# A change to a kernel

A Trainium2 kernel in Tile for eight cores. Each change is traced through the code before it is run; then its result is given, and at the end why.

## The inputs

From the reference program:

~~~python
kernel_name = 'mk_prb_d1_jaxref_r8_5d4ddb'
_drawn_inputs = setup_float32
def setup_float32(seed: int=0):
    np.random.seed(seed)
    _w = jnp.asarray
    def _L0_attn_setup():
        import jax, jax.numpy as jnp
        import numpy as np
        B, S, D = (2, 256, 128)
        H, DH = (16, 64)
        SCALE = DH ** (-0.5)
        key = jax.random.key(0)
        ks = jax.random.split(key, 5)
        def w(k, shape):
            return jax.random.normal(k, shape, dtype=jnp.float32) * 0.02
        return {'x': jax.random.normal(ks[0], (B, S, D), dtype=jnp.float32), 'Wq': w(ks[1], (D, H * DH)), 'Wk': w(ks[2], (D, H * DH)), 'Wv': w(ks[3], (D, H * DH)), 'Wo': w(ks[4], (H * DH, D)), 'bo': jnp.zeros((D,), dtype=jnp.float32)}
    _L0_attn_in = _L0_attn_setup()
    def _L0_ffn_setup():
        import jax, jax.numpy as jnp
        import numpy as np
        B, T, D, E = (4, 128, 128, 8)
        HD = 4 * D
        key = jax.random.key(0)
        k1, k2, k3, k4 = jax.random.split(key, 4)
        std = 0.5 * D ** (-0.5)
        bound = 3.0 ** 0.5 * std
        x = jax.random.normal(k1, (B, T, D), dtype=jnp.float32)
        router_w = jax.random.normal(k2, (E, D), dtype=jnp.float32) * 0.02
        expert_fc = jax.random.uniform(k3, (E, D, HD), dtype=jnp.float32, minval=-bound, maxval=bound)
        expert_proj = jax.random.normal(k4, (E, D, HD), dtype=jnp.float32) * 0.02
        return {'x': x, 'router_w': router_w, 'expert_fc': expert_fc, 'expert_proj': expert_proj}
    _L0_ffn_in = _L0_ffn_setup()
    _d = {'L0_attn_x': _L0_attn_in['x'], 'L0_attn_Wq': _L0_attn_in['Wq'], 'L0_attn_Wk': _L0_attn_in['Wk'], 'L0_attn_Wv': _L0_attn_in['Wv'], 'L0_attn_Wo': _L0_attn_in['Wo'], 'L0_attn_bo': _L0_attn_in['bo'], 'L0_ffn_router_w': _L0_ffn_in['router_w'], 'L0_ffn_expert_fc': _L0_ffn_in['expert_fc'], 'L0_ffn_expert_proj': _L0_ffn_in['expert_proj']}
    _x0 = _d['L0_attn_x']
    _d['L0_attn_x'] = jax.random.normal(jax.random.fold_in(jax.random.key(0), 1), (1, 2048, 128), dtype=_x0.dtype)
    del _x0
    return _d
def setup_float32(seed=0):
    import zlib
    import numpy as np
    out = dict(_drawn_inputs(seed))
    spreads = {'L0_attn_bo': (0.0, 0.316)}
    factors = {'L0_attn_Wq': 8.0, 'L0_attn_Wk': 8.0, 'L0_attn_Wv': 8.0, 'L0_attn_Wo': 8.0}
    for name, (base, spread) in spreads.items():
        noise = np.random.default_rng([zlib.crc32(name.encode()), seed]).standard_normal(out[name].shape)
        drawn = base * np.exp(spread * noise) if base else spread * noise
        out[name] = jnp.asarray(drawn.astype(out[name].dtype))
    for name, factor in factors.items():
        out[name] = (out[name] * factor).astype(out[name].dtype)
    return out
def setup_inputs():
    return {k: jnp.asarray(v).astype(jnp.bfloat16) for k, v in setup_float32(0).items()}
~~~

## The kernel

This version passes the check below.

~~~python
from contextlib import ExitStack
import concourse.bass as bass
from concourse import mybir
from concourse.masks import make_identity
BF = mybir.dt.bfloat16
F32 = mybir.dt.float32
ALU = mybir.AluOpType
ACTF = mybir.ActivationFunctionType
AX = mybir.AxisListType
ENG = mybir.EngineType
CORES = ("core_a", "core_b", "hbm")
GROUP = [list(range(8))]
LIMIT = 64.0
def input_shard_spec():
    return {
        "L0_attn_x": (None, CORES, None),
        "L0_attn_Wq": (None, CORES),
        "L0_attn_Wk": (None, CORES),
        "L0_attn_Wv": (None, CORES),
        "L0_ffn_expert_proj": (CORES, None, None),
    }
def sync_dep(tc, later, earlier, why):
    tc.add_manual_dep(later.ins, earlier.ins.name,
                      mybir.DependencyInfo(mybir.DependencyClass.Sync, mybir.DependencyReason.DATA), reason=why)
def kernel(tc, ins, outs):
    nc = tc.nc
    out = outs[0]
    x, wq, wk, wv = (ins["L0_attn_" + n] for n in ("x", "Wq", "Wk", "Wv"))
    wo, bo = ins["L0_attn_Wo"], ins["L0_attn_bo"]
    rw, fc, proj = (ins["L0_ffn_" + n] for n in ("router_w", "expert_fc", "expert_proj"))
    with tc.sbuf_pool(name="const", bufs=1) as cp, tc.sbuf_pool(name="work", bufs=2) as wp, \
            tc.sbuf_pool(name="pp", bufs=9) as pp, \
            tc.psum_pool(name="ps", bufs=2) as ps, tc.psum_pool(name="pb", bufs=2) as pb, tc.psum_pool(name="pa", bufs=1) as pa, \
            tc.manual_schedule(engines={ENG.PE, ENG.Activation, ENG.DVE, ENG.SP, ENG.Pool}), ExitStack() as stack:
        def C(shape, dt, name):
            return cp.tile(shape, dt, name=name)
        def S():
            return ps.tile([128, 2, 512], F32, name="S", tag="S")
        def B(dt=F32):
            return pb.tile([128, 512 if dt == F32 else 1024], dt, name="B", tag="B")
        exchange = []
        def post(key, last, dst, src, **pattern):
            cc, sems, shared = exchange[-1]
            if key not in shared:
                shared[key] = [next(sems), 0, []]
            entry = shared[key]
            entry[1] += cc.remote_dma_broadcast_einops(dst, src, remote_sem=entry[0], **pattern)
            entry[2].append(dst)
            if last:
                cc.wait_inc(entry[0], entry[1], acquire=entry[2])
        def gather(key, dst, src, last=True):
            post(key, last, dst, src, repeat="R p f -> S p R f")
        def alltoall(key, dst, src, last=True):
            post(key, last, dst, src, rearrange="R p S f -> S p R f")
        xt = [C([128, 128], BF, f"xt{t}") for t in range(2)]
        wk_s, wq_s, wv_s = C([128, 128], BF, "wk_s"), C([128, 128], BF, "wq_s"), C([128, 128], BF, "wv_s")
        nc.sync.dma_start(out=xt[0][:], in_=x[0, 0:128])
        nc.gpsimd.dma_start(out=wk_s[:], in_=wk[:, :])
        nc.sync.dma_start(out=xt[1][:], in_=x[0, 128:256])
        nc.sync.dma_start(out=wq_s[:], in_=wq[:, :])
        nc.sync.dma_start(out=wv_s[:], in_=wv[:, :])
        rw_s = C([8, 128], BF, "rw_s")
        nc.sync.dma_start(out=rw_s[:], in_=rw[:, :])
        pj_s = C([128, 512], BF, "pj_s")
        nc.sync.dma_start(out=pj_s[:], in_=proj[0])
        eps = C([128, 1], F32, "eps")
        nc.vector.memset(eps[:], 1e-5)
        warm = wp.tile([128, 1], F32, name="warm")
        nc.scalar.activation(warm[:], eps[:], ACTF.Sqrt)
        acc = [pa.tile([128, 512], F32, name=f"acc{i}") for i in range(2)]
        zero = C([128, 512], BF, "zero")
        nc.vector.memset(zero[:], 0.0)
        def spin(n, w=512):
            for _ in range(n):
                nc.tensor.matmul(acc[1][:, 0:w], lhsT=zero[:, 0:128], rhs=zero[:, 0:w], start=True, stop=True)
        spin(6)
        ident = C([128, 128], BF, "ident")
        make_identity(nc, ident[:])
        ones = C([128, 128], BF, "ones")
        nc.gpsimd.memset(ones[:], 1.0)
        iota8 = C([128, 8], F32, "iota8")
        nc.gpsimd.iota(iota8[:], pattern=[[1, 8]], base=0, channel_multiplier=0,
                       allow_small_or_imprecise_dtypes=True)
        v1 = C([128, 16, 2, 65], BF, "v1")
        nc.gpsimd.memset(v1[:, :, :, 64:65], 1.0)
        xall = [C([128, 8, 32 * nb], BF, f"xall{g}") for g, nb in enumerate((1, 3, 4))]
        pjt = C([128, 8, 512], BF, "pjt")
        kT = C([128, 2048], BF, "kT")
        qT = C([128, 8, 256], BF, "qT")
        otr = [C([128, 8, 128], BF, f"otr{t}") for t in range(2)]
        yall = [C([128, 8, 128], BF, f"yall{t}") for t in range(2)]
        accf = C([128, 2, 128], F32, "accf")
        og = [C([128, 8, 64 if u else 128], BF, f"og{u}") for u in range(3)]
        rest = C([128, 2, 8, 32], BF, "rest")
        ksq, qsq = C([128, 2048], BF, "ksq"), C([128, 2048], BF, "qsq")
        big = C([128, 4], BF, "big")
        y7 = [C([128, 128], BF, f"y7{u}") for u in range(3)]
        bigs = C([128, 8, 4], BF, "bigs")
        heads = C([128, 2], BF, "heads")
        unsafe = C([1, 1], mybir.dt.int32, "unsafe")
        mask = C([128, 2, 8], F32, "mask")
        xown = C([128, 2, 128], BF, "xown")
        shared = xall + [pjt, otr[0], otr[1], yall[0], yall[1], og[0], og[1], og[2], rest, bigs]
        cc = stack.enter_context(tc.collective(replica_groups=GROUP, shared_outs=[t[:] for t in shared], sems=7))
        exchange.append((cc, iter(cc.sems), {}))
        mvs, sds, xtp, evac = [], [], [], []
        raw = ps.tile([128, 2, 1024], BF, name="raw", tag="S")
        for t in range(2):
            nc.tensor.transpose(raw[:, 0, t * 128:(t + 1) * 128], xt[t][:], ident[:])
        for t in range(2):
            st = wp.tile([128, 6], F32, name="st")
            mv = C([128, 2], F32, f"mv{t}")
            nc.vector.bn_stats(out=st[:], in_=xt[t][:])
            nc.vector.bn_aggr(out=mv[:], in_=st[:])
            sd = wp.tile([128, 1], F32, name="sd")
            nc.scalar.activation(sd[:], mv[:, 1:2], ACTF.Sqrt, bias=eps[:])
            sds.append(sd)
            mvs.append(mv)
        xfirst = C([128, 32], BF, "xfirst")
        for t in range(2):
            xn = wp.tile([128, 128], BF, name="xn")
            rstd = wp.tile([128, 1], F32, name="rstd")
            nc.vector.reciprocal(rstd[:], sds[t][:])
            nc.vector.tensor_scalar(out=xn[:], in0=xt[t][:], scalar1=mvs[t][:, 0:1], scalar2=rstd[:],
                                    op0=ALU.subtract, op1=ALU.mult)
            xtp.append(B(BF))
            if t == 0:
                nc.tensor.transpose(xtp[0][:, 0:32], xn[0:32], ident[0:32, 0:32])
                nc.tensor.transpose(raw[:, 1, 0:128], xn[:], ident[:])
            else:
                nc.tensor.transpose(xtp[1][:, 0:128], xn[:], ident[:])
        nc.vector.tensor_copy(xfirst[:], xtp[0][:, 0:32])
        evac.append(nc.vector.tensor_copy(xown[:, 0], raw[:, 1, 0:128]))
        nc.tensor.transpose(raw[:, 0, 256:264], rw_s[:], ident[0:8, 0:8])
        evac.append(nc.vector.tensor_copy(xown[:, 1], xtp[1][:, 0:128]))
        nc.scalar.activation(warm[:], eps[:], ACTF.Exp)
        xraw = C([128, 264], BF, "xraw")
        nc.vector.tensor_copy(xraw[:], raw[:, 0, 0:264])
        bo_b = C([128, 128], BF, "bo_b")
        wo_s = C([128, 8, 128], BF, "wo_s")
        fc_s = [C([128, 2, 512], BF, f"fc_s{i}") for i in range(4)]
        for c in range(4):
            nc.tensor.matmul(acc[0][:, c * 128:(c + 1) * 128], lhsT=pj_s[:, c * 128:(c + 1) * 128], rhs=ident[:],
                             start=(c == 0), stop=True, skip_group_check=True)
        pjo = C([128, 512], BF, "pjo")
        gather("x0", xall[0][:], xfirst[:])
        gather("x1", xall[1][:], xown[:, 0, 32:128])
        gather("x2", xall[2][:], xown[:, 1])
        late = [nc.sync.dma_start(out=fc_s[i][:], in_=fc[2 * i:2 * i + 2].rearrange("e d h -> d e h")) for i in range(4)]
        late.append(nc.gpsimd.dma_start(out=bo_b[:], in_=bo[:].unsqueeze(0).broadcast_to([128, 128])))
        late.append(nc.sync.dma_start(out=wo_s[:], in_=wo.rearrange("(r p) d -> p r d", p=128)))
        for d in late:
            sync_dep(tc, d, evac[1], "the exchange of the tokens goes first on the DMA engines")
        nc.gpsimd.memset(heads[:], 0.0)
        nc.gpsimd.memset(heads[0:64, 0:1], 1.0)
        nc.gpsimd.memset(heads[64:128, 1:2], 1.0)
        lgs = C([128, 3, 8], F32, "lgs")
        def routing_mm():
            lg = B()
            for t in range(3):
                nc.tensor.matmul(lg[:, t * 8:t * 8 + 8], lhsT=xraw[:, t * 128:(t + 1) * 128] if t < 2 else ones[:],
                                 rhs=xraw[:, 256:264], start=(t == 0), stop=True, skip_group_check=True)
            nc.vector.tensor_copy(lgs[:].rearrange("p t e -> p (t e)"), lg[:, 0:24])
        mx8 = C([128, 2, 8], F32, "mx8")
        ix8 = C([128, 2, 8], mybir.dt.uint32, "ix8")
        ixf = C([128, 2], F32, "ixf")
        off = C([128, 2, 8], F32, "off")
        def routing_mean():
            for t in range(2):
                nc.gpsimd.tensor_scalar(out=off[:, t], in0=lgs[:, 2], scalar1=mvs[t][:, 0:1], scalar2=None, op0=ALU.mult)
            nc.gpsimd.tensor_tensor(lgs[:, 0:2], lgs[:, 0:2], off[:], op=ALU.subtract)
        def routing():
            for t in range(2):
                nc.vector.max(out=mx8[:, t], in_=lgs[:, t])
                nc.vector.max_index(out=ix8[:, t], in_max=mx8[:, t], in_values=lgs[:, t])
        def masks():
            nc.gpsimd.tensor_copy(ixf[:], ix8[:, :, 0])
            for t in range(2):
                nc.gpsimd.tensor_scalar(out=mask[:, t], in0=iota8[:], scalar1=ixf[:, t:t + 1], scalar2=None,
                                        op0=ALU.is_equal)
        def residual_start():
            for t in range(2):
                nc.gpsimd.tensor_tensor(accf[:, t], xt[t][:], bo_b[:], op=ALU.add)
        def square(dst, src):
            nc.gpsimd.tensor_tensor(dst, src, src, op=ALU.mult)
        def block(b):
            g, i = (0, 0) if b < 1 else (1, b - 1) if b < 4 else (2, b - 4)
            return xall[g][:, :, 32 * i:32 * i + 32]
        def keys(k, nk):
            g, i = (0, k) if k < 2 else (1, k - 2) if k < 8 else (2, k - 8)
            return xall[g][:].rearrange("p r f -> p (r f)")[:, i * 128:(i + nk) * 128]
        def q_mm(dst, j):
            nc.tensor.matmul(dst, lhsT=wq_s[:], rhs=block(j),
                             start=True, stop=True, skip_group_check=True)
        def q_one(j):
            s = B()
            q_mm(s[:, 0:256], j)
            nc.vector.tensor_copy(qT[:, j], s[:, 0:256])
        def q_two(j):
            s = B()
            q_mm(s[:, 0:256], j)
            q_mm(s[:, 256:512], j + 1)
            nc.vector.tensor_copy(qT[:, j:j + 2].rearrange("p j q -> p (j q)"), s[:])
        def k_mm(dst, k0, nk):
            nc.tensor.matmul(dst, lhsT=wk_s[:], rhs=keys(k0, nk), start=True, stop=True, skip_group_check=True)
        def k_copy(src, k0, nk):
            nc.vector.tensor_copy(kT[:, k0 * 128:(k0 + nk) * 128], src)
        def k_four(s, k0):
            k_mm(s[:], k0, 4)
            k_copy(s[:], k0, 4)
        def v_four(s, k0):
            for i in range(4):
                k = k0 + i
                nc.tensor.matmul(s[:, i * 128:(i + 1) * 128], lhsT=keys(k, 1), rhs=wv_s[:],
                                 start=(i == 0), stop=True, skip_group_check=True)
            nc.vector.tensor_copy(v1[:, k0:k0 + 4, :, 0:64], s[:].rearrange("p (k h d) -> p k h d", k=4, h=2))
        LAST = [(0, 128, 4 * i, 4) for i in range(4)] + [(q, 64, k, 8) for q in (128, 192) for k in (0, 8)]
        sS, pS = {}, {}
        def QK(n):
            j, kk = n // 8, n % 8
            s = sS[n] = S()
            q0, nq, k0, ni = (0, 256, 2 * kk, 2) if j < 7 else LAST[kk]
            for i in range(ni):
                k = k0 + i
                for h in range(2):
                    hs = slice(64 * h, 64 * h + 64)
                    nc.tensor.matmul(s[:, h, i * nq:(i + 1) * nq], lhsT=kT[hs, k * 128:(k + 1) * 128],
                                     rhs=qT[hs, j, q0:q0 + nq], start=(i == 0), stop=True, skip_group_check=True)
        def EXP(n):
            p = pS[n] = pp.tile([128, 2, 512], BF, name="p")
            nc.scalar.activation(p[:], sS.pop(n)[:], ACTF.Exp, scale=0.125)
        def PV(n):
            j, kk = n // 8, n % 8
            p = pS.pop(n)
            if j == 7:
                q0, nq, k0, ni = LAST[kk]
                for i in range(ni):
                    k = k0 + i
                    for h in range(2):
                        if nq == 128:
                            o, start = acc[0][:, h * 65:h * 65 + 65], k == 0 and h == 0
                        else:
                            o, start = acc[q0 == 128][64 * h:64 * h + 64, 0:65], k == 0
                        nc.tensor.matmul(o, lhsT=p[:, h, i * nq:(i + 1) * nq], rhs=v1[:, k, h, :], start=start, stop=(k == 15),
                                         skip_group_check=True)
                return
            for i in range(2):
                k = kk * 2 + i
                for h in range(2):
                    for u in range(2):
                        c = (h * 2 + u) * 65
                        for rb in range(2):
                            rs = slice(64 * rb, 64 * rb + 64)
                            nc.tensor.matmul(acc[rb][:, c:c + 65],
                                             lhsT=p[rs, h, i * 256 + u * 128:i * 256 + (u + 1) * 128],
                                             rhs=v1[rs, k, h, :],
                                             start=(k == 0 and h == 0 and u == 0), stop=(k == 15),
                                             skip_group_check=True)
        ons = {}
        def normalise(j):
            on = ons[j] = wp.tile([128, 2, 2, 64], BF, name="on")
            rl = wp.tile([128, 4, 1], F32, name="rl")
            half = wp.tile([128, 260], F32, name="half")
            nc.vector.tensor_copy(half[:], acc[0][:, 0:260])
            osum = wp.tile([128, 4, 65], F32, name="osum")
            nc.vector.tensor_tensor(osum[:].rearrange("p a b -> p (a b)"), acc[1][:, 0:260], half[:], op=ALU.add)
            nc.vector.reciprocal(rl[:], osum[:, :, 64:65])
            nc.vector.tensor_tensor(on[:].rearrange("p u h d -> p h u d"),
                                    osum[:, :, 0:64].rearrange("p (h u) d -> p h u d", h=2),
                                    rl[:].rearrange("p (h u) o -> p h u o", h=2).broadcast_to([128, 2, 2, 64]),
                                    op=ALU.mult)
        def normalise_last(u):
            if u == 0:
                on = wp.tile([128, 2, 64], BF, name="on7")
                rl = wp.tile([128, 2, 1], F32, name="rl7")
                src = acc[0][:, 0:130].rearrange("p (h d) -> p h d", d=65)
                nc.vector.reciprocal(rl[:], src[:, :, 64:65])
                nc.vector.tensor_tensor(on[:], src[:, :, 0:64], rl[:].broadcast_to([128, 2, 64]), op=ALU.mult)
            else:
                on = wp.tile([128, 64], BF, name="on8")
                rl = wp.tile([128, 1], F32, name="rl8")
                nc.vector.reciprocal(rl[:], acc[u == 1][:, 64:65])
                nc.vector.tensor_scalar(out=on[:], in0=acc[u == 1][:, 0:64], scalar1=rl[:], scalar2=None, op0=ALU.mult)
            ons[u] = on[:]
        def turn(on):
            s = B()
            nc.tensor.matmul(s[:, 0:128], lhsT=on.rearrange("p h d -> p (h d)"), rhs=ident[:], start=True, stop=True)
            ot = wp.tile([128, 128], BF, name="ot7")
            nc.vector.tensor_copy(ot[:], s[:, 0:128])
            return ot
        def send_last(u):
            on = ons.pop(u)
            if u == 0:
                gather("og0", og[0][:], turn(on)[:])
                return
            s = B()
            for h in range(2):
                hs = slice(64 * h, 64 * h + 64)
                nc.tensor.matmul(s[hs, 0:64], lhsT=on[hs], rhs=ident[hs, hs], start=True, stop=True, skip_group_check=True)
            ot = wp.tile([128, 64], BF, name="ot8")
            nc.vector.tensor_copy(ot[:], s[:, 0:64])
            gather(f"og{u}", og[u][:], ot[:])
        hl = C([128, 2, 128], BF, "hl")
        def split():
            nc.vector.tensor_copy(hl[:, 0], accf[:, 1])
            nc.vector.tensor_tensor(hl[:, 1], accf[:, 1], hl[:, 0], op=ALU.subtract)
        def residual():
            s = B()
            for i in range(2):
                nc.tensor.matmul(s[:, 32 * i:32 * i + 32], lhsT=hl[:, i], rhs=ident[:, 96:128], start=(i == 0), stop=True,
                                 skip_group_check=True)
            rt = wp.tile([128, 64], BF, name="rt")
            nc.vector.tensor_copy(rt[:], s[:, 0:64])
            for i in range(2):
                gather("rest", rest[:, i], rt[:, 32 * i:32 * i + 32], last=(i == 1))
        ys = {}
        PIECES = ((0, 4), (4, 6), (6, 8))
        def output_last(u, r0=0, r1=8):
            if r0 == 0:
                ys[u] = acc[1] if u == 0 else ps.tile([128, 1024 if u == 2 else 512], F32, name="So", tag="S")
            s = ys[u]
            lo, hi = PIECES[u]
            n = 32 * (hi - lo)
            parts = ((slice(0, n), 0, slice(0, 128)),) if u < 2 else \
                ((slice(0, 64), 0, slice(0, 64)), (slice(64, 128), 512, slice(64, 128)))
            for i in range(2 if r0 == 0 else 0):
                for rows, at0, cols in parts:
                    nc.tensor.matmul(s[rows, at0:at0 + cols.stop - cols.start], lhsT=rest[:, i, lo:hi].rearrange("p r f -> p (r f)"),
                                     rhs=ident[:, cols], start=(i == 0), stop=False, skip_group_check=True)
            for r in range(r0, r1):
                for rows, at0, cols in parts:
                    nc.tensor.matmul(s[rows, at0:at0 + cols.stop - cols.start], lhsT=og[u][:, r], rhs=wo_s[:, r, cols],
                                     start=False, stop=(r == 7), skip_group_check=True)
        def store_last(u):
            lo, hi = PIECES[u]
            s, y = ys.pop(u), y7[u]
            to = out[0].rearrange("(r t p) d -> r t p d", t=2, p=128)[lo:hi, 1, 96:128]
            if u < 2:
                n = 32 * (hi - lo)
                nc.vector.tensor_copy(y[0:n], s[0:n, 0:128])
                (nc.sync, nc.gpsimd)[u].dma_start(out=to, in_=y[0:n])
            else:
                left = nc.vector.tensor_copy(y[0:64, 0:64], s[0:64, 0:64])
                right = nc.scalar.copy(y[0:64, 64:128], s[64:128, 512:576])
                tc.declare_no_dep(right.ins, left.ins, reason="the two halves of the columns are apart")
                d = nc.sync.dma_start(out=to, in_=y[0:64])
                for half in (left, right):
                    sync_dep(tc, d, half, "the store takes both halves")
        def norms(src, c):
            s = B()
            for i in range(16):
                nc.tensor.matmul(s[:, 2 * i:2 * i + 2], lhsT=src[:, i * 128:(i + 1) * 128], rhs=heads[:],
                                 start=(i == 0), stop=True, skip_group_check=True)
            nc.vector.tensor_reduce(out=big[:, c:c + 2], in_=s[:, 0:32].rearrange("p (i h) -> p h i", h=2), axis=AX.X, op=ALU.max)
        top = C([32, 1], BF, "top")
        def norms_max():
            s = B()
            nc.tensor.matmul(s[0:32, 0:128], lhsT=bigs[:].rearrange("p r c -> p (r c)"), rhs=ident[:], start=True, stop=True)
            nc.vector.tensor_reduce(out=top[:], in_=s[0:32, 0:128], axis=AX.X, op=ALU.max)
        def norms_flag():
            s = B()
            nc.tensor.matmul(s[0:1, 0:32], lhsT=top[:], rhs=ident[0:32, 0:32], start=True, stop=True)
            tops = wp.tile([1, 8, 4], F32, name="tops")
            nc.vector.tensor_copy(tops[:].rearrange("p r c -> p (r c)"), s[0:1, 0:32])
            nc.vector.tensor_tensor(tops[:, :, 0:2], tops[:, :, 0:2], tops[:, :, 2:4], op=ALU.mult)
            most = wp.tile([1, 1], F32, name="most")
            nc.vector.tensor_reduce(out=most[:], in_=tops[:, :, 0:2], axis=AX.XY, op=ALU.max)
            nc.vector.tensor_scalar(out=unsafe[:], in0=most[:], scalar1=float((8 * LIMIT) ** 2), scalar2=None, op0=ALU.is_gt)
        onall = C([128, 32, 64], BF, "onall")
        headf = C([128, 2], F32, "headf")
        def guarded():
            nc.vector.tensor_copy(headf[:], heads[:])
            with tc.For_i(0, 2) as h:
                mine = wp.tile([128, 1], F32, name="mine")
                nc.vector.tensor_copy(mine[:], headf[:, bass.ds(h, 1)])
                vh = wp.tile([128, 16, 64], BF, name="vh")
                nc.vector.tensor_copy(vh[:].rearrange("p k d -> p k () d"), v1[:, :, bass.ds(h, 1), 0:64])
                with tc.For_i(0, 16) as i:
                    qc = wp.tile([128, 128], BF, name="qc")
                    nc.vector.tensor_scalar(out=qc[:], in0=qT[:].rearrange("p j q -> p (j q)")[:, bass.ds(i * 128, 128)],
                                            scalar1=mine[:], scalar2=None, op0=ALU.mult)
                    ss = [S(), S()]
                    for c in range(4):
                        nc.tensor.matmul(ss[c // 2][:, c % 2], lhsT=qc[:], rhs=kT[:, c * 512:(c + 1) * 512], start=True, stop=True)
                    mx = wp.tile([128, 2], F32, name="mx")
                    for c in range(2):
                        nc.vector.tensor_reduce(out=mx[:, c:c + 1], in_=ss[c][:].rearrange("p b f -> p (b f)"), axis=AX.X, op=ALU.max)
                    nm = wp.tile([128, 1], F32, name="nm")
                    nc.vector.tensor_tensor(nm[:], mx[:, 0:1], mx[:, 1:2], op=ALU.max)
                    nc.vector.tensor_scalar_mul(nm[:], nm[:], -0.125)
                    pg = wp.tile([128, 2, 1024], BF, name="pg")
                    ls = wp.tile([128, 2], F32, name="ls")
                    for c in range(2):
                        nc.scalar.activation(pg[:, c], ss[c][:].rearrange("p b f -> p (b f)"), ACTF.Exp, bias=nm[:],
                                             scale=0.125, accum_out=ls[:, c:c + 1])
                    rg = wp.tile([128, 1], F32, name="rg")
                    nc.vector.tensor_tensor(rg[:], ls[:, 0:1], ls[:, 1:2], op=ALU.add)
                    nc.vector.reciprocal(rg[:], rg[:])
                    pt = wp.tile([128, 16, 128], BF, name="pt")
                    for c in range(2):
                        tp = B(BF)
                        for k in range(8):
                            nc.tensor.transpose(tp[:, k * 128:(k + 1) * 128], pg[:, c, k * 128:(k + 1) * 128], ident[:])
                        nc.vector.tensor_copy(pt[:, 8 * c:8 * c + 8].rearrange("p c f -> p (c f)"), tp[:])
                    for k in range(16):
                        nc.tensor.matmul(acc[0][:, 0:64], lhsT=pt[:, k], rhs=vh[:, k], start=(k == 0), stop=(k == 15))
                    nc.vector.tensor_scalar(out=onall[:, bass.ds(i * 2 + h, 1)].rearrange("p o d -> p (o d)"), in0=acc[0][:, 0:64],
                                            scalar1=rg[:], scalar2=None, op0=ALU.mult)
        hqs, hrs = {}, {}
        def expert_h(e, b):
            s = B()
            for c in range(2):
                nc.tensor.matmul(s[:, c * 256:(c + 1) * 256],
                                 lhsT=fc_s[e // 2][:, e % 2, (2 * b + c) * 128:(2 * b + c + 1) * 128],
                                 rhs=xown[:].rearrange("p t f -> p (t f)"), start=(c == 0), stop=True, skip_group_check=True)
            hr = pp.tile([128, 512], BF, name="hr", bufs=4)
            nc.vector.tensor_scalar_max(hr[:], s[:], 0.0)
            if b == 0:
                hqs[e] = wp.tile([128, 4, 256], BF, name="hq")
            nc.gpsimd.tensor_tensor(hqs[e][:, 2 * b:2 * b + 2].rearrange("p c f -> p (c f)"), hr[:], hr[:], op=ALU.mult)
        def expert_o(e):
            s = B()
            hq = hqs.pop(e)
            for t in range(2):
                for c in range(4):
                    nc.tensor.matmul(s[:, t * 128:(t + 1) * 128], lhsT=hq[:, c, t * 128:(t + 1) * 128],
                                     rhs=pjt[:, e, c * 128:(c + 1) * 128], start=(t == 0 and c == 0), stop=(c == 3),
                                     skip_group_check=True)
            for t in range(2):
                nc.vector.scalar_tensor_tensor(out=accf[:, t], in0=s[:, t * 128:(t + 1) * 128],
                                               scalar=mask[:, t, e:e + 1], in1=accf[:, t], op0=ALU.mult, op1=ALU.add)
        def send(j):
            on = ons.pop(j)
            ot = wp.tile([128, 8, 32], BF, name="ot")
            s = B()
            for u in range(2):
                nc.tensor.matmul(s[:, u * 128:(u + 1) * 128], lhsT=on[:, u].rearrange("p h d -> p (h d)"),
                                 rhs=ident[:], start=(u == 0), stop=True, skip_group_check=True)
            nc.vector.tensor_copy(ot[:].rearrange("p r f -> p (r f)"), s[:, 0:256])
            alltoall("o" + "0000112"[j], otr[j // 4][:, :, 32 * (j % 4):32 * (j % 4) + 32], ot[:], last=j in (3, 5, 6))
        def output(t, lo, hi, key, last=True):
            output_add(output_mm(t, hi), t, lo, hi, key, last)
        def output_mm(t, hi, s=None, r0=0, r1=8):
            s = s or B()
            for r in range(r0, r1):
                nc.tensor.matmul(s[0:hi, 0:128], lhsT=otr[t][:, r, 0:hi], rhs=wo_s[:, r], start=(r == 0), stop=(r == 7))
            return s
        def output_add(s, t, lo, hi, key, last=True):
            y = wp.tile([128, 128], BF, name="y")
            nc.vector.tensor_tensor(y[lo:hi], s[lo:hi, 0:128], accf[lo:hi, t], op=ALU.add)
            gather(key, yall[t][lo:hi], y[lo:hi], last=last)
        def store(t, lo, hi, queue):
            queue.dma_start(out=out[0].rearrange("(r t p) d -> t p r d", t=2, p=128)[t, lo:hi], in_=yall[t][lo:hi])
        s = B()
        s1 = B()
        k_mm(s1[:, 0:256], 0, 2)
        q_mm(s[:, 0:256], 0)
        nc.scalar.copy(qT[:, 0], s[:, 0:256])
        nc.scalar.copy(pjo[:], acc[0][:])
        gather("pj", pjt[:], pjo[:])
        k_copy(s1[:, 0:256], 0, 2)
        k_mm(acc[1][:], 2, 4)
        QK(0)
        k_mm(acc[0][:, 0:256], 6, 2)
        k_copy(acc[1][:, 0:256], 2, 2)
        QK(1)
        k_copy(acc[1][:, 256:512], 4, 2)
        k_copy(acc[0][:, 0:256], 6, 2)
        events = {}
        def at(n, f, *a):
            events.setdefault(n, []).append(lambda: f(*a))
        at(0, lambda: k_four(B(), 8))
        at(1, lambda: k_four(B(), 12))
        at(2, lambda: v_four(acc[0], 0))
        at(2, lambda: v_four(acc[1], 4))
        at(3, lambda: v_four(B(), 8))
        at(3, lambda: v_four(B(), 12))
        at(5, q_one, 1)
        at(7, residual_start)
        at(7, routing_mm)
        at(7, routing_mean)
        at(12, routing)
        at(12, masks)
        for i, n in enumerate((16, 17, 18, 19)):
            at(n, lambda i=i: square(ksq[:, i * 512:(i + 1) * 512], kT[:, i * 512:(i + 1) * 512]))
        for i, n in enumerate((26, 27, 33, 49)):
            at(n, lambda i=i: square(qsq[:, i * 512:(i + 1) * 512], qT[:, 2 * i:2 * i + 2].rearrange("p j q -> p (j q)")))
        for j in range(7):
            at(8 * j + 8, normalise, j)
            at(8 * j + 11, send, j)
        at(7, q_one, 2)
        at(19, q_two, 3)
        for e, n in enumerate((9, 13, 21, 23, 29, 37, 39, 45)):
            at(n, expert_h, e, 0)
            at(n, expert_h, e, 1)
        for e, n in enumerate((15, 17, 25, 31, 33, 41, 47, 49)):
            at(n, expert_o, e)
        at(27, q_two, 5)
        at(43, q_one, 7)
        at(35, norms, ksq, 0)
        at(51, norms, qsq, 2)
        at(51, lambda: gather("big", bigs[:], big[:]))
        at(54, split)
        at(58, residual)
        at(53, output, 0, 0, 128, "y0", False)
        at(55, output, 1, 0, 64, "y0")
        at(55, store, 0, 0, 128, nc.sync)
        at(55, store, 1, 0, 64, nc.sync)
        at(57, norms_max)
        at(59, norms_flag)
        at(60, normalise_last, 0)
        at(61, send_last, 0)
        at(62, normalise_last, 1)
        late_y = []
        at(62, lambda: late_y.append(output_mm(1, 96, None, 0, 4)))
        at(63, send_last, 1)
        at(64, normalise_last, 2)
        at(64, lambda: output_mm(1, 96, late_y[0], 4, 8))
        at(64, lambda: output_add(late_y[0], 1, 64, 96, "y1"))
        at(64, output_last, 0, 0, 2)
        at(64, send_last, 2)
        at(64, store, 1, 64, 96, nc.scalar)
        at(64, output_last, 0, 2, 8)
        at(64, store_last, 0)
        at(64, output_last, 1)
        at(64, store_last, 1)
        at(64, output_last, 2)
        at(64, store_last, 2)
        pv_at = {0: 4, 1: 5, 2: 5, 3: 6, 4: 6, 5: 7, 6: 8, 7: 8}
        for n in range(9, 56, 2):
            pv_at[n - 1] = n + 1
        for j in range(1, 8):
            pv_at[8 * j] = 8 * j + 2
        for n in range(64 + 1):
            if 0 < n and n + 1 < 64:
                QK(n + 1)
            if n < 64:
                EXP(n)
            if n == 52:
                stack.close()
                cc = stack.enter_context(tc.collective(replica_groups=GROUP, shared_outs=[t[:] for t in [otr[1], rest] + yall + og], sems=7))
                exchange.append((cc, iter(cc.sems), {}))
            for i in range(64):
                if pv_at.get(i, i + 1) == n:
                    PV(i)
            for ev in events.get(n, ()):
                ev()
            if n == 62:
                flag = nc.values_load(unsafe[0:1, 0:1], min_val=0, max_val=1)
        stack.close()
        with tc.If(flag != 0):
            with tc.collective(replica_groups=GROUP, shared_outs=[t[:] for t in otr + yall + og], sems=7) as cc:
                exchange.append((cc, iter(cc.sems), {}))
                guarded()
                for j in range(7):
                    ons[j] = onall[:, 4 * j:4 * j + 4].rearrange("p (u h) d -> p u h d", u=2)
                    send(j)
                for u in range(2):
                    ot = turn(onall[:, 28 + 2 * u:30 + 2 * u])
                    if u == 0:
                        gather("og0", og[0][:], ot[:])
                    else:
                        for i in range(2):
                            gather(f"og{i + 1}", og[i + 1][:], ot[:, 64 * i:64 * i + 64])
                output(0, 0, 128, "y0", False)
                output(1, 0, 96, "y0")
                store(0, 0, 128, nc.sync)
                store(1, 0, 96, nc.sync)
                for u in range(3):
                    output_last(u)
                    store_last(u)
~~~

## The check

Each version is built for the chip and then run in the instruction-level simulator with its race detector on. The run must end, and the outputs must be finite and agree with the reference within bounds. A version can fail by a data race, a semaphore race, a deadlock, NaN or inf, wrong values, a read of memory that it has not written, or a refusal by the build. The simulator fills memory that was never written with NaN and refuses most reads of bytes that still belong to an earlier tile. Tile gives a tile its slot at its first write; tiles of one tag take their slots in the order in which the code first writes them, while other ready work may be reordered; a deadlock over slots is found when the kernel is built.

## Change 1, to the kernel above

~~~diff
--- before.py
+++ after.py
@@ -66,7 +66,7 @@
         eps = C([128, 1], F32, "eps")
         nc.vector.memset(eps[:], 1e-5)
         warm = wp.tile([128, 1], F32, name="warm")
-        nc.scalar.activation(warm[:], eps[:], ACTF.Sqrt)
+        nc.scalar.activation(warm[:], eps[:], ACTF.Exp)
         acc = [pa.tile([128, 512], F32, name=f"acc{i}") for i in range(2)]
         zero = C([128, 512], BF, "zero")
         nc.vector.memset(zero[:], 0.0)
@@ -103,7 +103,7 @@
         shared = xall + [pjt, otr[0], otr[1], yall[0], yall[1], og[0], og[1], og[2], rest, bigs]
         cc = stack.enter_context(tc.collective(replica_groups=GROUP, shared_outs=[t[:] for t in shared], sems=7))
         exchange.append((cc, iter(cc.sems), {}))
-        mvs, sds, xtp, evac = [], [], [], []
+        mvs, rstds, xtp, evac = [], [], [], []
         raw = ps.tile([128, 2, 1024], BF, name="raw", tag="S")
         for t in range(2):
             nc.tensor.transpose(raw[:, 0, t * 128:(t + 1) * 128], xt[t][:], ident[:])
@@ -112,16 +112,14 @@
             mv = C([128, 2], F32, f"mv{t}")
             nc.vector.bn_stats(out=st[:], in_=xt[t][:])
             nc.vector.bn_aggr(out=mv[:], in_=st[:])
-            sd = wp.tile([128, 1], F32, name="sd")
-            nc.scalar.activation(sd[:], mv[:, 1:2], ACTF.Sqrt, bias=eps[:])
-            sds.append(sd)
+            rstd = wp.tile([128, 1], F32, name="rstd")
+            nc.gpsimd.tensor_scalar(out=rstd[:], in0=mv[:, 1:2], scalar1=1e-5, scalar2=-0.5, op0=ALU.add, op1=ALU.pow)
+            rstds.append(rstd)
             mvs.append(mv)
         xfirst = C([128, 32], BF, "xfirst")
         for t in range(2):
             xn = wp.tile([128, 128], BF, name="xn")
-            rstd = wp.tile([128, 1], F32, name="rstd")
-            nc.vector.reciprocal(rstd[:], sds[t][:])
-            nc.vector.tensor_scalar(out=xn[:], in0=xt[t][:], scalar1=mvs[t][:, 0:1], scalar2=rstd[:],
+            nc.vector.tensor_scalar(out=xn[:], in0=xt[t][:], scalar1=mvs[t][:, 0:1], scalar2=rstds[t][:],
                                     op0=ALU.subtract, op1=ALU.mult)
             xtp.append(B(BF))
             if t == 0:
@@ -133,7 +131,6 @@
         evac.append(nc.vector.tensor_copy(xown[:, 0], raw[:, 1, 0:128]))
         nc.tensor.transpose(raw[:, 0, 256:264], rw_s[:], ident[0:8, 0:8])
         evac.append(nc.vector.tensor_copy(xown[:, 1], xtp[1][:, 0:128]))
-        nc.scalar.activation(warm[:], eps[:], ACTF.Exp)
         xraw = C([128, 264], BF, "xraw")
         nc.vector.tensor_copy(xraw[:], raw[:, 0, 0:264])
         bo_b = C([128, 128], BF, "bo_b")
~~~

### Trace

1. The diff, hunk by hunk.
 - Hunk 1: the first `warm` activation uses `ACTF.Exp` in place of `ACTF.Sqrt`; it reads `eps` and writes `warm` (pool `wp`).
 - Hunk 2: the list `sds` becomes `rstds`.
 - Hunk 3: the `sd` tile, its ScalarE Sqrt and the VectorE `reciprocal` go. A Pool `tensor_scalar` with `add` 1e-5 then `pow` -0.5 reads `mv[:, 1:2]` and writes `rstd` `[128, 1]` F32, tag `rstd`, two slots. `xn` now takes `rstds[t]`.
 - Hunk 4: the second `warm` activation (Exp) goes. No PSUM bank and no semaphore is named in any hunk.

2. Names. Is any removed name still read? `sds` was read only by `nc.vector.reciprocal(rstd[:], sds[t][:])`, which is deleted. `warm` appears now in one write, and no printed line ever read it. `rstds` is defined in the `mvs, rstds, xtp, evac` line and appended once per trip before the second loop indexes it. `eps` keeps its writer, `nc.vector.memset(eps[:], 1e-5)`, and one reader, the warm activation; exp of 1e-5 is about 1.00001, hence finite.

3. Value. The old path is 1 / sqrt(var + eps). The new one, with op0 add and op1 pow, is (var + 1e-5) ** -0.5, the same function. The order of the scalars matters: scalar1=1e-5 goes with op0, scalar2=-0.5 with op1. Column 1 of `mv` is the variance, as in the removed `mv[:, 1:2]` operand of Sqrt. A variance is non-negative, so the base is at least about 1e-5 and no NaN or inf arises; for normally drawn tokens it lies near 1. The result is F32 and `xn` is rounded to BF as before. A last-bit difference vanishes in that rounding or moves single bf16 elements by one step.

4. Slots of tag `rstd`. Both tiles now live across two loops. In the first loop t=0 writes `rstd` into slot 0 and t=1 writes into slot 1; `wp` has `bufs=2`. The second loop reads slot 0, then slot 1. Would a third tile of the tag ask for a slot earlier? There are only these two trips, and later code uses `rl`, `rl7`, `rl8` and `rg`. No allocation waits on a reader. Tag `st` also has two tiles in two slots, and `warm` has one fewer write.

5. Ordering of the new cross-engine edges. VectorE writes `mv` by `bn_aggr`, Pool reads it, Pool writes `rstd`, VectorE reads it in `xn`. All are tiles under Tile, whose dependency hook tracks them and emits the waits; `manual_schedule` names engines but no printed line turns this off, and no printed line orders the comparable Pool writes (`off`, `mask`) by hand either. The nearest Pool compute in front is `v1`'s memset, which touches other bytes. The Trainium skill warns that consecutive Pool instructions do not order different Q7 cores; here each core reads and writes only its own partitions, and the two trips touch separate tiles, so no stale cross-core read arises.

6. Could the added Pool instructions close a cycle? Pool in program order: the wk load, whatever `make_identity` puts there, memsets, `iota`, any collective entry work, then pow for t=0 and t=1. VectorE in program order: stats for t=0, stats for t=1, then `xn` for t=0. Both aggregates precede VectorE's first wait on Pool, so pow 0 and pow 1 can each start. VectorE earlier needs only `xt` loads and its memsets. The sends `x0`, `x1`, `x2` come after `xfirst` and `xown`, after both pow instructions in the code. The internals of the collective entry are not printed; what the lines show has no back edge.

7. Operand legality. Pool cannot touch PSUM; `mv` and `rstd` are both in SBUF, so that bar is not met. F32 in and out, `[128, 1]` each, with immediate scalars. Does Pool accept `pow`? The kernel uses Pool `tensor_scalar` with `mult` and `is_equal`; for `pow` the Trainium skill does not say. This remains the one legality risk.

8. ScalarE tables. After the change the first activation asks for Exp, and the later ones are Exp and copies. The skill's page on ScalarE states that the back end places a load before any activation that needs a set and that copy is in every set, so dropping the second warm call removes only a prefetch. `EXP(0)` reads `S` tiles, never `warm`.

9. Weighing. The riskiest new access is VectorE's read of `rstds[t]` written by Pool; two slots for two tiles and Tile's tracked edge close it. Values match the old formula. The unresolved point is whether the build and the simulator take `ALU.pow` on Pool. The forecast is a pass.

Verdict before the run: it passes the check (chance of passing: 88 in 100).

### Result

The version was refused by the build.

~~~text
AssertionError: tensor_scalar on nc.gpsimd: op0=add and op1=pow must each be one of bypass, add, subtract, mult, max, min, is_equal, is_gt, is_ge, is_le, is_lt, the Pool engine's TENSOR_SCALAR op set (neuron-cc: NCC_IXCG966 "Instruction engine check failed (Pool)"; a bit-vector op pair is a Vector-engine-only form there, NCC_IBIR766). not_equal and the bit-vector ops run on nc.vector.tensor_scalar; divide, pow, mod and abs_max on neither engine's tensor_scalar
~~~

## Trying a fix

Step 7 left open whether Pool accepts `pow`; the message refuses `op1=pow` in the `rstd` `tensor_scalar`, while `op0=add` is listed. VectorE's `tensor_scalar` lacks `pow` too, so changing engines cannot help. Ln, then Exp with scale -0.5, gives the same value on ScalarE without restoring Sqrt.

~~~diff
--- before.py
+++ after.py
@@ -114,5 +114,7 @@
             nc.vector.bn_aggr(out=mv[:], in_=st[:])
             rstd = wp.tile([128, 1], F32, name="rstd")
-            nc.gpsimd.tensor_scalar(out=rstd[:], in0=mv[:, 1:2], scalar1=1e-5, scalar2=-0.5, op0=ALU.add, op1=ALU.pow)
+            lnv = wp.tile([128, 1], F32, name="lnv")
+            nc.scalar.activation(lnv[:], mv[:, 1:2], ACTF.Ln, bias=eps[:])
+            nc.scalar.activation(rstd[:], lnv[:], ACTF.Exp, scale=-0.5)
             rstds.append(rstd)
             mvs.append(mv)
~~~

exp(-0.5 * ln(var + eps)) equals the wanted reciprocal root, and its argument is positive. The two `lnv` slots match the room the removed `sd` took. Both `rstd` tiles fit their two slots, and Tile tracks the edges from `mv` through `lnv` to `xn`. The new risks are the build's handling of Ln and small rounding differences; both weigh little. Chance of passing: 93 in 100.

The patched version passed the check.

The run confirms that the build takes Ln and Exp here and that the values agree within the bounds; the patched version was not run on a chip. The patch cures the fault for the check, since the refused instruction is gone. It gives up part of the change: ScalarE again stands between `mv` and `xn`, and whether Ln and Exp share one table load is not shown.

## Why change 1 failed

The rule comes from the message: on Pool each of `op0` and `op1` of a `tensor_scalar` must be in its op set. It is an assertion of the build, so the simulator never ran, and it does not concern memory, dtype or shape. Before the change, the inverse root came from a ScalarE `Sqrt` with `bias=eps[:]` and `nc.vector.reciprocal`, which needed no `pow`.

On a chip. The build refuses this version, so no program exists and nothing reaches a chip.

The trace in hindsight. Step 7 reached the deciding place by asking "Does Pool accept `pow`?" and called it "the one legality risk". Step 9 forecast a pass with that question unanswered. The printed kernel gave a warning, though not the rule: its Pool `tensor_scalar` lines use only `mult` and `is_equal`, and its VectorE `tensor_scalar` lines only `subtract`, `mult` and `is_gt`. Nothing printed before the run showed `pow` accepted on either engine. The op set stands in the message alone, so the code could support a doubt but not a decision.

Steps 2, 4 and 6 hold against the code: `sds` and `warm` have no remaining reader, tag `rstd` has two tiles in two slots, and both `bn_aggr` precede the first `xn`. Step 3's formula is right, and the patched version reaches the same value as exp(-0.5 * ln(var + eps)).

To carry over. When a change adds or alters a Pool `tensor_scalar`, check each of `op0` and `op1` against the engine's op set for that instruction; `pow` is in neither Pool's nor VectorE's.
